# A change to a kernel

A Trainium2 kernel in raw Bass. Each change is traced through the code before it is run; then its result is given, and at the end why.

## The inputs

The reference program's inputs, by name, type and shape:

~~~text
x: float32 [2, 1024, 512]
ctx_1024: float32 [2, 2048, 512]
g_xattn: float32 [1]
g_ffn: float32 [1]
L0_xattn_cos: float32 [2048, 32]
L0_xattn_sin: float32 [2048, 32]
L0_xattn_ln_lat_g: float32 [512]
L0_xattn_ln_lat_b: float32 [512]
L0_xattn_ln_ctx_g: float32 [512]
L0_xattn_ln_ctx_b: float32 [512]
L0_xattn_Wq: float32 [512, 1024]
L0_xattn_Wkv: float32 [512, 2048]
L0_xattn_Wo: float32 [1024, 512]
L0_xattn_bo: float32 [512]
L0_ffn_rhs: float32 [512, 512]
~~~

## The kernel

This version passes the check below. Parts that the changes do not touch are left out, as marked.

~~~python
from contextlib import ExitStack
import concourse.bass as bass
from concourse import mybir
F32 = mybir.dt.float32
F32R = mybir.dt.float32r
BF16 = mybir.dt.bfloat16
ALU = mybir.AluOpType
ACT = mybir.ActivationFunctionType
AX = mybir.AxisListType
P = 128
BATCH = 2
NQ = 1024
NS = 2048
DIM = 512
HEADS = 16
DHEAD = 64
HALF = DHEAD // 2
INNER = HEADS * DHEAD
KT = DIM // P
CH = 512
CT = CH // P
QCH = BATCH * NQ // CH
CCH = BATCH * NS // CH
QUADS = HEADS // 4
PAIRS = HEADS // 2
# ... lines 26 to 31 stand in the diff
CLIP_HIGH = 59874.14171519782
INT8_MAX = 127.0
ROUND = 12582912.0
def flamingo_kernel(
    nc: bass.Bass,
    x: bass.AP,
    context: bass.AP,
    g_xattn: bass.AP,
    g_ffn: bass.AP,
    cos_t: bass.AP,
    sin_t: bass.AP,
    affines: bass.AP,
    wq: bass.AP,
    wkv: bass.AP,
    wo: bass.AP,
    bo: bass.AP,
    rhs_t: bass.AP,
    out: bass.AP,
):
# ... lines 51 to 58 stand in the diff
        ident = sb("ident", [P, P])
        ident_bf = sb("ident_bf", [P, P], BF16)
        ones = sb("ones", [P, P])
        eps_col = sb("eps_col", [P, 1])
        gates = sb("gates", [P, 2])
        gate_tanh = sb("gate_tanh", [P, 2])
        with ExitStack() as early:
# ... lines 66 to 68 left out
            tok = esb("tok", [P, KT, CH])
        k_st = [sb("k_st0", [P, 2, NS], F32R)]
        q_st = [sb("q_st0", [P, 2, NQ], F32R)]
        v_st = [sb("v_st0", [P, STEPS, P])]
        o_raw = sb("o_raw", [P, NQ])
        o_out = sb("o_out", [P, NQ])
        kqv_in = [sem(f"kqv_in{i}") for i in range(2)]
        v_stored = [sem(f"v_stored{i}") for i in range(CT)]
        def load_pair(sp, slot, b, quad, j, pair):
            for a in range(2):
                for part in range(2):
                    for half in range(2):
                        row = a * DHEAD + half * HALF
                        sp.dma_start(k_st[slot][row:row + HALF, part, :].bitcast(F32),
                                     k_scr[b, quad, 2 * part + half, bass.ds((j + a) * HALF, HALF), :]
                                     ).then_inc(kqv_in[slot], 16)
            sp.dma_start(q_st[slot][:, :, :].bitcast(F32),
                         q_scr[b, bass.ds(pair * P, P), :, :]).then_inc(kqv_in[slot], 16)
            sp.dma_start(v_st[slot][:, :, :],
                         v_scr[bass.ds(b * NS, NS), bass.ds(pair * P, P)].rearrange("(t p) d -> p t d", p=P)
                         ).then_inc(kqv_in[slot], 16)
        with ExitStack() as stage:
            projections(nc, stage, x, context, cos_t, sin_t, affines, wq, wkv, q_scr, k_scr, v_scr,
                        ident, ident_bf, ones, eps_col, g_xattn, g_ffn, gates, gate_tanh, w_stage, raw, tok, load_pair,
                        v_stored)
        with ExitStack() as scratch:
# ... lines 95 to 97 left out
            diag = ssb("diag", [P, KT, P])
            bo_row = ssb("bo_row", [P, DIM])
        late = Late(sb, sem, o_raw, o_out)
        ends = PairEnds(late, sum_scr, rec_scr, o_scr)
        with ExitStack() as stage:
            attention(nc, stage, load_pair, k_st, q_st, v_st, kqv_in, v_stored, late, ends, gate_tanh, wo, bo, rhs_t,
                      rhs_raw, rhs_int, diag, bo_row, o_scr, ident, ident_bf, ones)
        with ExitStack() as stage:
            output(nc, stage, x, o_scr, out, late, ends, gate_tanh, ident_bf, eps_col)
class Late:
    def __init__(self, sb, sem, o_raw, o_out):
        self.o_in = sb("o_in", [P, 2, OT, P])
        self.o_hi = sb("o_hi", [P, 2, OT, P], F32R)
        self.wo_hi = sb("wo_hi", [P, OT, DIM], F32R)
        self.wo_lo = sb("wo_lo", [P, OT, DIM], F32R)
        self.rhs_qt = sb("rhs_qt", [P, KT, DIM], BF16)
        self.scale_row = sb("scale_row", [P, DIM])
        self.bo_gated = sb("bo_gated", [P, DIM])
# ... lines 116 to 179 stand in the diff
    def sb(name, shape, dt=F32):
        return ctx.enter_context(nc.sbuf_tensor(name, shape, dt))
    def ps(name, shape, dt=F32):
        return ctx.enter_context(nc.psum_tensor(name, shape, dt))
    def sem(name):
        return ctx.enter_context(nc.semaphore(name))
    return sb, ps, sem
def split_product(pe, acc, stationary, moving, waits=((), (), ())):
    terms = [(s, m) for a, b in ((0, 0), (1, 0), (0, 1))
             for s, m in zip(stationary[a], moving[b], strict=True)]
    for n, (s, m) in enumerate(terms):
# ... lines 191 to 193 left out
        last = pe.matmul(acc, s, m, start=(n == 0), stop=(n == len(terms) - 1))
    return last
def projections(nc, ctx, x, context, cos_t, sin_t, affines, wq, wkv, q_scr, k_scr, v_scr,
                ident, ident_bf, ones, eps_col, g_xattn, g_ffn, gates, gate_tanh, w_stage, raw, tok, load_pair,
                v_stored):
    sb, ps, sem = tools(nc, ctx)
# ... lines 200 to 207 left out
    tok_hi = sb("tok_hi", [P, 2, KT, CH], F32R)
    tok_lo = sb("tok_lo", [P, 2, KT, CH], F32R)
    wkv_hi = sb("wkv_hi", [P, KT, 2 * INNER], F32R)
    QSLOT = 4
    with ExitStack() as latents_only:
# ... lines 213 to 215 left out
        q_hi = lsb("q_hi", [P, QSLOT, CH], F32R)
# ... lines 217 to 250 left out
    CHUNK = (slice(0, CT), moments_made, meanvar_made, std_made, rstd_made, normed)
# ... lines 252 to 281 left out
    def slot_read(eng, n):
        if isinstance(n, int) and n < 2:
            return
        if isinstance(n, int) and n < QCH + 2:
            eng.wait_ge(q_summed, MT * (n - 1))
        else:
            eng.wait_ge(k_summed, QUADS * (n - QCH - 1))
    block = ctx.enter_context(nc.Block())
    @block.sync
    def _(sp):
# ... lines 292 to 295 left out
        def load_rope(c, slot, s0):
            if not isinstance(c, int) or c >= 2:
                sp.wait_ge(k_rotated, 2 * QUADS * (c - 1))
            for f, table in enumerate((cos_t, sin_t)):
                for j in range(4):
                    sp.dma_start(rope[j * HALF:(j + 1) * HALF, slot, f, :],
                                 table[:, bass.ds(s0, CH)]).then_inc(rope_in[slot], 16)
        def load_stage(w):
# ... lines 304 to 310 left out
            if w < 2:
                for k in range(2):
                    row = (2 * w + k) * P
                    sp.dma_start(w_stage[:, s, k * INNER:(k + 1) * INNER], wq[row:row + P, :]).then_inc(stage_in[s], 16)
            else:
                row = (w - 2) * P
                for k in range(2):
                    sp.dma_start(w_stage[:, s, k * INNER:(k + 1) * INNER],
                                 wkv[row:row + P, k * INNER:(k + 1) * INNER]).then_inc(stage_in[s], 16)
# ... lines 320 to 348 left out
        def store_v(c, t, tok0):
            sp.wait_ge(v_copied, CT * c + t + 1)
            sp.dma_start(v_scr[bass.ds(tok0 + t * P, P), :], v_out[:, t, :]).then_inc(v_stored[t], 16)
        def store_k(c, quad, b, s0, part):
# ... lines 353 to 355 left out
            for half in range(2):
                sp.dma_start(k_scr[b, quad, 2 * part + half, :, bass.ds(s0, CH)],
                             t[:, s, half, :].bitcast(F32)).then_inc(k_stored[s], 16)
        def context_chunk(c, slot, ahead, order=IN_TURN):
            b, s0, tok0 = sp.snap(c // 4), sp.snap((c % 4) * CH), sp.snap(c * CH)
            for what, j in order:
# ... lines 362 to 367 left out
                before = order[order.index(("v", j)) - 1]
# ... lines 369 to 393 left out
    def _(pool):
        pool.memset(ident[:, :], 0.0).then_inc(consts_set, 1)
        pool.memset(ident_bf[:, :], 0.0).then_inc(consts_set, 1)
        pool.memset(ones[:, :], 1.0).then_inc(consts_set, 1)
# ... lines 398 to 414 left out
    def _(act):
        def split_weight(w):
# ... lines 417 to 419 left out
            act.activation(dst, w_stage[:, s, :], ACT.Copy).then_inc(w_hi_made, 1)
        def sqrt(p, part=CHUNK):
# ... lines 422 to 424 left out
        def affine(n):
# ... lines 426 to 428 left out
            for k in range(KT):
                act.wait_ge(turned, KT * n + k + 1)
                act.activation(tok[:, k, :], turn_ps[:, k, :], ACT.Identity, bias=gains[:, which + 1, k:k + 1],
                               scale=gains[:, which, k:k + 1]).then_inc(affine_made, 1)
        act.dma_start(gates[:, 0:1], g_xattn.broadcast_to((P, 1))).then_inc(gates_in, 16)
        act.dma_start(gates[:, 1:2], g_ffn.broadcast_to((P, 1))).then_inc(gates_in, 16)
# ... lines 435 to 446 left out
        for n in range(QCH):
            for m in range(MT):
# ... lines 449 to 452 left out
                act.activation(q_hi[:, g % QSLOT, :], proj_ps[:, g % 4, :], ACT.Copy).then_inc(q_hi_made, 1)
# ... lines 454 to 463 left out
        def context_chunk(c, slot, ahead, order=IN_TURN):
            if ahead:
                sqrt(last_pass(c + QCH + 1))
            for what, j in order:
                if what == "k":
# ... lines 469 to 475 left out
                    act.activation(k_raw[:, j % 2, :, :], banks(what, j, order), ACT.Copy).then_inc(k_copied, 1)
# ... lines 477 to 480 left out
                act.activation(v_out[:, j, :], banks(what, j, order), ACT.Copy).then_inc(v_copied, 1)
# ... lines 482 to 490 left out
    def _(dve):
        def measure(n, slot, p, again, part=CHUNK):
# ... lines 493 to 499 left out
            for t in range(CT)[tiles]:
                last = dve.bn_stats(moments[:, t, :], raw[:, slot, t, :])
            last.then_inc(moments_made, 1)
            dve.wait_ge(moments_made, p + 1)
            dve.memset(spacer[:, :], 0.0)
            for t in range(CT)[tiles]:
                last = dve.bn_aggr(meanvar[:, t, :], moments[:, t, :])
            last.then_inc(meanvar_made, 1)
        def chunk_turn(n):
            return n // 2 + 1
        def normalise(slot, p, part=CHUNK):
            tiles, _, _, std_made, rstd_made, normed = part
            dve.wait_ge(std_made, p + 1)
            dve.reciprocal(rstd[:, tiles], std[:, tiles]).then_inc(rstd_made, 1)
            dve.wait_ge(rstd_made, p + 1)
            for t in range(CT)[tiles]:
                last = dve.tensor_scalar(raw[:, slot, t, :], raw[:, slot, t, :], meanvar[:, t, 0:1],
                                         rstd[:, t:t + 1], ALU.subtract, ALU.mult)
            last.then_inc(normed, 1)
        def tok_split(n, slot):
            slot_read(dve, n)
            for half in range(2):
                rows = slice(half * KT // 2, (half + 1) * KT // 2)
                dve.wait_ge(affine_made, KT * n + rows.stop)
                last = dve.tensor_copy(tok_hi[:, slot, rows, :], tok[:, rows, :])
            last.then_inc(tok_hi_made, 1)
# ... lines 526 to 554 left out
        def context_chunk(c, slot, ahead):
# ... lines 556 to 559 left out
            for j in range(QUADS):
# ... lines 561 to 563 left out
                for f, made in ((0, k_cos), (1, k_sin)):
                    last = dve.tensor_tensor(made[:, :, :], k_raw[:, s, :, :],
                                             rope[:, slot, f:f + 1, :].broadcast_to((P, 2, CH)), ALU.mult)
                last.then_inc(k_turning, 1)
# ... lines 568 to 571 left out
                dve.tensor_tensor(k_rot[:, s, 1, :], k_cos[:, 1, :], k_sin[:, 0, :], ALU.add).then_inc(k_rotated, 1)
# ... lines 573 to 589 left out
    def _(pe):
        def turn(n, slot):
# ... lines 592 to 598 left out
            for k in range(KT):
                if not isinstance(n, int) or n >= 1:
                    pe.wait_ge(affine_made, KT * (n - 1) + k + 1)
                for t in range(FRONT_TILES if parted else 0, CT):
                    last = pe.transpose(turn_ps[:, k, t * P:(t + 1) * P], raw[:, slot, t, k * P:(k + 1) * P],
                                        ident[:, :])
                last.then_inc(turned, 1)
# ... lines 606 to 608 left out
        for n in range(QCH):
            slot = n % 2
            for m in range(MT):
# ... lines 612 to 614 left out
                last = split_product(
# ... lines 616 to 619 left out
                last.then_inc(q_summed, 1)
                if m == (4 if n == 0 else 3):
                    turn(n + 1, 1 - slot)
        pe.wait_ge(w_hi_made, 6)
        pe.wait_ge(wkv_lo_made, 4)
        def context_chunk(c, slot, ahead, order=IN_TURN):
            for what, j in order:
                if what == "k":
                    if order is K_AHEAD and j == 3:
                        pe.wait_ge(affine_made, KT * (QCH + CCH))
                    elif not (isinstance(c, int) and c == 0 and j == 0):
                        pe.wait_ge(k_copied, QUADS * c + j)
                    for half in range(2):
                        if isinstance(c, int) and c == 0 and j == 0:
                            pe.wait_ge(q_lo_made, QCH * MT - 1 + half)
                        cols = (2 * j + half) * P
                        last = split_product(
                            pe, banks(what, j, order)[:, half, :],
                            [[w[:, k, cols:cols + P] for k in range(KT)] for w in (wkv_hi, wkv_lo)],
                            [[t[:, slot, k, :] for k in range(KT)] for t in (tok_hi, tok_lo)],
                            [[(tok_hi_made, c + QCH + 1)], [], [(tok_lo_made, c + QCH + 1)]])
                    last.then_inc(k_summed, 1)
                    continue
                if not (isinstance(c, int) and c == 0 and j == 0) and not (order is K_AHEAD and j == 3):
                    pe.wait_ge(v_copied, CT * c + j)
                for half in range(2):
                    cols = INNER + half * CH
                    last = split_product(
                        pe, banks(what, j, order)[:, half, :],
                        [[t[:, slot, k, j * P:(j + 1) * P] for k in range(KT)] for t in (tok_hi, tok_lo)],
                        [[w[:, k, cols:cols + CH] for k in range(KT)] for w in (wkv_hi, wkv_lo)])
                last.then_inc(v_summed, 1)
                if j == 1 and ahead:
                    turn(c + QCH + 1, 1 - slot)
        context_chunk(0, 0, True)
        with pe.Fori(0, CCH // 2 - 1) as i:
            for slot in (1, 0):
                context_chunk(2 * i + 2 - slot, slot, True)
        context_chunk(CCH - 1, 1, False, K_AHEAD)
# ... lines 659 to 678 stand in the diff
    clipped = sem("clipped")
    added = sem("added")
    valued = sem("valued")
    summed = sem("summed")
    bo_in = sem("bo_in")
# ... lines 684 to 688 left out
    diag_made = sem("diag_made")
    rhs_turned = sem("rhs_turned")
    rhs_copied = sem("rhs_copied")
    row_made = sem("row_made")
    row_copied = sem("row_copied")
# ... lines 694 to 700 stand in the diff
        body(0, 0)
        body(1, 1)
        with eng.Fori(1, ALLPAIRS // 2 - 1) as i:
            for slot in range(2):
                body(2 * i + slot, slot)
        body(ALLPAIRS - 2, 0)
        body(ALLPAIRS - 1, 1)
    block = ctx.enter_context(nc.Block())
    @block.sync
    def _(sp):
# ... lines 711 to 718 stand in the diff
        sp.dma_start(rhs_raw[:, :, :], rhs_t.rearrange("(t p) k -> p t k", p=P)).then_inc(rhs_in, 16)
        for w in range(WO_PIECES):
            if w == 1:
                load(1, 1, 0, 1)
            if w:
                sp.wait_ge(wo_lo_made, w)
# ... lines 725 to 858 stand in the diff
            if k in (3, 5, 7, 9):
                t = (k - 3) // 2
                if t == 0:
                    dve.wait_ge(rhs_in, 16)
                dve.tensor_reduce(rhs_amax[:, t:t + 1], rhs_raw[:, t, :], AX.X, ALU.max,
                                  apply_absolute_value=True).then_inc(rhs_step, 1)
            if k == 11:
                dve.wait_ge(rhs_step, KT)
                dve.tensor_scalar(rhs_scale[:, :], rhs_amax[:, :], 1e-12, 1.0 / INT8_MAX, ALU.max,
                                  ALU.mult).then_inc(rhs_step, 1)
                dve.wait_ge(rhs_step, KT + 1)
                dve.reciprocal(rhs_inv[:, :], rhs_scale[:, :]).then_inc(rhs_step, 1)
            if k in range(12, 12 + 3 * KT):
                op, t = divmod(k - 12, KT)
                row = rhs_raw[:, t, :]
                dve.wait_ge(rhs_step, KT + 2 if op == 0 else KT + 3 + (op - 1) * KT + t)
                if op == 0:
                    made = dve.tensor_scalar(row, row, rhs_inv[:, t:t + 1], ROUND, ALU.mult, ALU.add)
                elif op == 1:
                    made = dve.tensor_scalar(row, row, ROUND + INT8_MAX, ROUND - INT8_MAX, ALU.min, ALU.max)
# ... lines 879 to 910 stand in the diff
        pool.wait_ge(bo_in, 16)
        pool.tensor_scalar(late.bo_gated[:, :], bo_row[:, :], gate_tanh[:, 0:1], None, ALU.mult)
        for w in range(WO_PIECES):
            rows = slice(2 * w, 2 * w + 2)
            pool.wait_ge(wo_hi_made, w + 1)
            pool.tensor_tensor(late.wo_lo[:, rows, :], wo_raw[:, :, :], late.wo_hi[:, rows, :].bitcast(F32),
                               ALU.subtract).then_inc(wo_lo_made, 1)
def output(nc, ctx, x, o_scr, out, late, ends, gate_tanh, ident_bf, eps_col):
    sb, ps, sem = tools(nc, ctx)
    TILES = BATCH * NQ // P
    TPB = NQ // P
    DEPTH = 5
    PEELED = TPB
    LAST = ALLPAIRS - 1
# ... lines 925 to 965 left out
    def first(t, k=1):
        return isinstance(t, int) and t < k
    def is_last(t):
        return isinstance(t, int) and t == TILES - 1
    def there(t):
        return not isinstance(t, int) or 0 <= t < TILES
    def all_turns(eng, turn):
        for t in range(PEELED):
            turn(t, [(t - k) % 2 for k in range(DEPTH + 1)])
        with eng.Fori(PEELED // 2, TILES // 2) as i:
            for j in range(2):
                turn(2 * i + j, [(j - k) % 2 for k in range(DEPTH + 1)])
        for t in range(TILES, TILES + DEPTH):
            turn(t, [(t - k) % 2 for k in range(DEPTH + 1)])
    def mid_slot(eng, t):
        return t % 4 if isinstance(t, int) else eng.snap(t % 4)
    block = ctx.enter_context(nc.Block())
    @block.sync
    def _(sp):
        def load_x(t, s, row):
            if not first(t, 2):
                sp.wait_ge(biased, t - 1)
            sp.dma_start(x_in[:, s, :], x[bass.ds(row, P), :]).then_inc(x_loaded[s], 16)
        def turn(t, slots):
            b, col, row = sp.snap(t // TPB), sp.snap((t % TPB) * P), sp.snap((t - 1) * P)
            s = slots[0]
            if there(t) and not first(t, 2):
                sp.wait_ge(o_lo_made, t - 1)
                sp.dma_start(late.o_in[:, s, :, :],
                             o_scr[b, :, bass.ds(col, P)].rearrange("(k p) n -> p k n", p=P)
# ... lines 996 to 1007 stand in the diff
    @block.tensor
    def _(pe):
        def turn(t, slots):
            terms = []
            if there(t - 1):
                s = slots[1]
                pe.wait_ge(late.o_hi_made, t)
                if not first(t - 1, 2):
# ... lines 1016 to 1018 left out
            def attend(part):
                for n in part:
                    last = pe.matmul(wo_ps[:, slots[1], :], *terms[n], start=(n == 0), stop=(n == 3 * OT - 1))
                return last
            if terms:
                attend(range(0, 2 * OT))
            if there(t - 3):
                s = slots[3]
                pe.wait_ge(int_made, t - 2)
                if not first(t - 3, 2):
                    pe.wait_ge(qt_copied, t - 4)
                for k in range(KT):
                    last = pe.transpose(turn_ps[:, s, k, :], y_int[:, s, k * P:(k + 1) * P], ident_bf[:, :])
                last.then_inc(int_turned, 1)
# ... lines 1033 to 1035 left out
            if there(t - 3):
                pe.wait_ge(qt_copied, t - 2)
                if not first(t - 3, 2):
                    pe.wait_ge(z_made, t - 4)
                for k in range(KT):
                    last = pe.matmul(ffn_ps[:, s, :], y_qt[:, s, k, :], late.rhs_qt[:, k, :],
                                     start=(k == 0), stop=(k == KT - 1))
                last.then_inc(multiplied, 1)
        all_turns(pe, turn)
    @block.scalar
    def _(act):
        def turn(t, slots):
            if there(t) and not first(t):
# ... lines 1049 to 1052 left out
                act.activation(late.o_hi[:, s, :, :], late.o_in[:, s, :, :], ACT.Copy).then_inc(late.o_hi_made, 1)
# ... lines 1054 to 1057 left out
            if there(t - 3):
# ... lines 1059 to 1062 left out
                act.activation(y_qt[:, s, :, :], turn_ps[:, s, 0:KT, :], ACT.Copy).then_inc(qt_copied, 1)
            if there(t - 5):
                s = slots[5]
                row = act.snap((t - 5) * P)
# ... lines 1067 to 1072 left out
    def _(dve):
        def measure(t, slots):
# ... lines 1075 to 1079 left out
            dve.scalar_tensor_tensor(out=x_mid[:, s4, :], in0=wo_ps[:, s, :], scalar=gate_tanh[:, 0:1],
                                     in1=x_bias[:, s, :], op0=ALU.mult, op1=ALU.add).then_inc(mid_made, 1)
# ... lines 1082 to 1087 left out
        def finish(t, slots):
            s, s4 = slots[4], mid_slot(dve, t - 4)
            dve.wait_ge(multiplied, t - 3)
            if not first(t - 4, 2):
                dve.wait_ge(res_made, t - 5)
            dve.scalar_tensor_tensor(out=z[:, s, :], in0=ffn_ps[:, s, :], scalar=lgate[:, s4, :],
                                     in1=late.scale_row[:, :], op0=ALU.mult, op1=ALU.mult).then_inc(z_made, 1)
        def quantise(t, slots):
# ... lines 1096 to 1098 left out
            dve.reciprocal(rstd[:, :], std[:, s, :]).then_inc(chain, 1)
# ... lines 1100 to 1108 left out
            dve.reciprocal(linv[:, :], lscale[:, :]).then_inc(chain, 1)
            dve.wait_ge(chain, base + 6)
            dve.tensor_scalar(y_round[:, :], y[:, :], linv[:, 0:1], ROUND, ALU.mult, ALU.add).then_inc(chain, 1)
# ... lines 1112 to 1114 left out
            dve.wait_ge(chain, base + 8)
            if not first(t - 2, 2):
                dve.wait_ge(int_turned, t - 3)
            dve.tensor_scalar(y_int[:, s, :], y_clip[:, :], ROUND, None, ALU.subtract).then_inc(int_made, 1)
        def turn(t, slots):
# ... lines 1120 to 1126 stand in the diff
            if there(t - 2):
                quantise(t, slots)
            if ending:
                finish(t, slots)
        all_turns(dve, turn)
    @block.gpsimd
    def _(pool):
        def turn(t, slots):
# ... lines 1135 to 1139 left out
            if there(t - 1):
                s = slots[1]
                pool.wait_ge(x_loaded[s], 16 * ((t - 1) // 2 + 1))
                if not first(t - 1, 2):
                    pool.wait_ge(mid_made, t - 2)
                pool.tensor_tensor(x_bias[:, s, :], x_in[:, s, :], late.bo_gated[:, :], ALU.add).then_inc(biased, 1)
            if there(t - 4):
                s, s4 = slots[4], mid_slot(pool, t - 4)
                pool.wait_ge(z_made, t - 3)
                if not first(t - 4, 2) and not is_last(t - 4):
                    pool.wait_ge(res_stored[s], 16 * ((t - 4) // 2))
                pool.tensor_tensor(last_res[:, :] if is_last(t - 4) else res[:, s, :], z[:, s, :], x_mid[:, s4, :],
                                   ALU.add).then_inc(res_made, 1)
            if isinstance(t, int) and t == 5:
                for half in range(2):
                    ends.normalise(pool, LAST, half)
        all_turns(pool, turn)
# ... lines 1157 to 1188 left out
~~~

## The check

Each version is built for the chip and then run in the instruction-level simulator with its race detector on. The run must end, and the outputs must be finite and agree with the reference within bounds. A version can fail by a data race, a semaphore race, a deadlock, NaN or inf, wrong values, a read of memory that it has not written, or a refusal by the build. The simulator fills memory that was never written with NaN and refuses most reads of bytes that still belong to an earlier tile. The race detector takes semaphore waits and drains, with what follows from them, as order. Queue order serves between TensorE's matmuls and transposes, except in the row-tile case below; on another engine it does not order a compute instruction's write after an earlier compute instruction's read, whatever the distance. It also counts as data races, when nothing orders them, two engines on one PSUM bank and 32-partition quadrant, reads included; two matmuls from different row tiles of one tiling mode into one bank and quadrant; and two Pool instructions in which different Q7 cores both read or both write the same 16 partitions, the cores being counted from each operand's start partition. A wait on an engine's compute instruction covers its earlier compute instructions. Most reads of SBUF or PSUM bytes last written under another tensor's name are refused, padding included.

## Change 1, to the kernel above

~~~diff
--- before.py
+++ after.py
@@ -26,6 +26,7 @@
 ALLPAIRS = BATCH * PAIRS
 STEPS = NS // P
 OT = INNER // P
+SUM_ROWS = P // 4
 EPS = 1e-5
 SCALE = DHEAD**-0.5
 CLIP_LOW = 1.670170079024566e-05
@@ -51,8 +52,8 @@
     q_scr = nc.dram_tensor("q_scr", (BATCH, INNER, 2, NQ), F32, kind="Internal").ap()
     k_scr = nc.dram_tensor("k_scr", (BATCH, QUADS, 4, P, NS), F32, kind="Internal").ap()
     v_scr = nc.dram_tensor("v_scr", (BATCH * NS, INNER), F32, kind="Internal").ap()
-    sum_scr = nc.dram_tensor("sum_scr", (ALLPAIRS, 2, NQ), F32, kind="Internal").ap()
-    rec_scr = nc.dram_tensor("rec_scr", (ALLPAIRS, 2, NQ), F32, kind="Internal").ap()
+    sum_scr = nc.dram_tensor("sum_scr", (ALLPAIRS, 2, 4, CH), F32, kind="Internal").ap()
+    rec_scr = nc.dram_tensor("rec_scr", (ALLPAIRS, 2, 2, CH), F32, kind="Internal").ap()
     o_scr = nc.dram_tensor("o_scr", (BATCH, INNER, NQ), F32, kind="Internal").ap()
     with ExitStack() as ctx:
         sb, _, sem = tools(nc, ctx)
@@ -116,64 +117,68 @@
         self.o_raw = o_raw
         self.o_out = o_out
         self.recip = sb("recip", [P, NQ])
-        self.sum_row = sb("sum_row", [P, NQ])
-        self.sum_sq = sb("sum_sq", [P, 2, NQ // P])
-        self.rec_sq = sb("rec_sq", [P, 2, NQ // P])
+        self.sum_row = sb("sum_row", [P, CH])
+        self.sum_sq = sb("sum_sq", [P, 2, 4, CH // P])
+        self.sum_both = sb("sum_both", [P, 2, 2, CH // P])
+        self.rec_sq = sb("rec_sq", [P, 2, 2, CH // P])
         self.o_loaded = [sem(f"o_loaded{i}") for i in range(2)]
         self.o_hi_made = sem("o_hi_made3")
         self.sum_copied = sem("sum_copied")
         self.sum_stored = sem("sum_stored")
-        self.sum_in = sem("sum_in")
+        self.sum_in = [sem(f"sum_in{i}") for i in range(2)]
+        self.sum_joined = sem("sum_joined")
         self.rec_made = sem("rec_made")
-        self.rec_stored = sem("rec_stored")
-        self.rec_in = sem("rec_in")
+        self.rec_stored = [sem(f"rec_stored{i}") for i in range(2)]
+        self.rec_in = [sem(f"rec_in{i}") for i in range(2)]
         self.o_copied = sem("o_copied")
         self.o_made = sem("o_made")
-        self.o_stored = sem("o_stored")
+        self.o_stored = [sem(f"o_stored{i}") for i in range(2)]
 class PairEnds:
     def __init__(self, late, sum_scr, rec_scr, o_scr):
         self.late, self.sum_scr, self.rec_scr, self.o_scr = late, sum_scr, rec_scr, o_scr
-    def store_sums(self, sp, n):
+    def store_sums(self, sp, n, half):
         late = self.late
-        sp.wait_ge(late.sum_copied, n + 1)
-        sp.dma_start(self.sum_scr[n], late.sum_row[0:P:DHEAD, :]).then_inc(late.sum_stored, 16)
-    def load_sums(self, sp, n):
+        sp.wait_ge(late.sum_copied, 2 * n + half + 1)
+        sp.dma_start(self.sum_scr[n, half], late.sum_row[0:P:SUM_ROWS, :]).then_inc(late.sum_stored, 16)
+    def load_sums(self, sp, n, half):
         late = self.late
-        sp.wait_ge(late.sum_stored, 16 * (n + 1))
-        sp.dma_start(late.sum_sq[:, :, :], self.sum_scr[n].rearrange("a (p j) -> p a j", p=P)
-                     ).then_inc(late.sum_in, 16)
-    def store_reciprocals(self, sp, n):
+        sp.wait_ge(late.sum_stored, 16 * (2 * n + half + 1))
+        sp.dma_start(late.sum_sq[:, half, :, :], self.sum_scr[n, half].rearrange("g (p j) -> p g j", p=P)
+                     ).then_inc(late.sum_in[half], 16)
+    def store_reciprocals(self, sp, n, half):
         late = self.late
-        sp.wait_ge(late.rec_made, n + 1)
-        sp.dma_start(self.rec_scr[n].rearrange("a (p j) -> p a j", p=P), late.rec_sq[:, :, :]
-                     ).then_inc(late.rec_stored, 16)
-    def load_reciprocals(self, sp, n):
+        sp.wait_ge(late.rec_made, 2 * n + half + 1)
+        sp.dma_start(self.rec_scr[n, half].rearrange("a (p j) -> p a j", p=P), late.rec_sq[:, half, :, :]
+                     ).then_inc(late.rec_stored[half], 16)
+    def load_reciprocals(self, sp, n, half):
         late = self.late
-        sp.wait_ge(late.rec_stored, 16 * (n + 1))
+        sp.wait_ge(late.rec_stored[half], 16 * (n + 1))
         for a in range(2):
-            sp.dma_start(late.recip[a * DHEAD:(a + 1) * DHEAD, :],
-                         self.rec_scr[n, a:a + 1, :].broadcast_to((DHEAD, NQ))).then_inc(late.rec_in, 16)
-    def fetch_reciprocals(self, sp, n):
-        for step in (self.store_sums, self.load_sums, self.store_reciprocals, self.load_reciprocals):
-            step(sp, n)
-    def store_output(self, sp, n, b, pair):
+            sp.dma_start(late.recip[a * DHEAD:(a + 1) * DHEAD, half * CH:(half + 1) * CH],
+                         self.rec_scr[n, half, a:a + 1, :].broadcast_to((DHEAD, CH))).then_inc(late.rec_in[half], 16)
+    def store_output(self, sp, n, half, b, pair):
         late = self.late
-        sp.wait_ge(late.o_made, 2 * (n + 1))
-        sp.dma_start(self.o_scr[b, bass.ds(pair * P, P), :], late.o_out[:, :]).then_inc(late.o_stored, 16)
-    def reciprocals(self, dve, n):
+        cols = slice(half * CH, (half + 1) * CH)
+        sp.wait_ge(late.o_made, 2 * n + half + 1)
+        sp.dma_start(self.o_scr[b, bass.ds(pair * P, P), cols], late.o_out[:, cols]
+                     ).then_inc(late.o_stored[half], 16)
+    def reciprocals(self, dve, n, half):
         late = self.late
-        dve.wait_ge(late.sum_in, 16 * (n + 1))
+        turn = 2 * n + half
+        dve.wait_ge(late.sum_in[half], 16 * (n + 1))
+        dve.tensor_tensor(late.sum_both[:, half, :, :], late.sum_sq[:, half, 0:2, :], late.sum_sq[:, half, 2:4, :],
+                          ALU.add).then_inc(late.sum_joined, 1)
+        dve.wait_ge(late.sum_joined, turn + 1)
         if not isinstance(n, int) or n >= 1:
-            dve.wait_ge(late.rec_stored, 16 * n)
-        dve.reciprocal(late.rec_sq[:, :, :], late.sum_sq[:, :, :]).then_inc(late.rec_made, 1)
+            dve.wait_ge(late.rec_stored[half], 16 * n)
+        dve.reciprocal(late.rec_sq[:, half, :, :], late.sum_both[:, half, :, :]).then_inc(late.rec_made, 1)
     def normalise(self, eng, n, half):
         late = self.late
-        cols = slice(half * NQ // 2, (half + 1) * NQ // 2)
-        if half == 0:
-            eng.wait_ge(late.rec_in, 32 * (n + 1))
-            eng.wait_ge(late.o_copied, n + 1)
-            if not isinstance(n, int) or n >= 1:
-                eng.wait_ge(late.o_stored, 16 * n)
+        cols = slice(half * CH, (half + 1) * CH)
+        eng.wait_ge(late.rec_in[half], 32 * (n + 1))
+        eng.wait_ge(late.o_copied, 2 * n + half + 1)
+        if not isinstance(n, int) or n >= 1:
+            eng.wait_ge(late.o_stored[half], 16 * n)
         eng.tensor_tensor(late.o_out[:, cols], late.o_raw[:, cols], late.recip[:, cols], ALU.mult
                           ).then_inc(late.o_made, 1)
 def tools(nc, ctx):
@@ -659,20 +664,25 @@
 def attention(nc, ctx, load_pair, k_st, q_st, v_st, kqv_in, v_stored, late, ends, gate_tanh, wo, bo, rhs_t,
               rhs_raw, rhs_int, diag, bo_row, o_scr, ident, ident_bf, ones):
     sb, ps, sem = tools(nc, ctx)
-    PSLOT = 4
+    BATCH_UNITS = 4
+    UNITS = 2 * STEPS
+    BATCHES = UNITS // BATCH_UNITS
+    HALF_BATCHES = BATCHES // 2
+    BANKS = 3
+    ADDS = 2 * HALF_BATCHES - 1
     k_st.append(sb("k_st1", [P, 2, NS], F32R))
     q_st.append(sb("q_st1", [P, 2, NQ], F32R))
     v_st.append(sb("v_st1", [P, STEPS, P]))
-    prob = sb("prob", [P, PSLOT, 2, NQ])
-    prob_sum = sb("prob_sum", [P, 2, 2, NQ])
+    prob = sb("prob", [P, 2, BATCH_UNITS, 2 * CH])
+    prob_sum = sb("prob_sum", [P, 2, 2, 2, CH])
     wo_raw = sb("wo_raw", [P, 2, DIM])
     rhs_amax = sb("rhs_amax", [P, KT])
     rhs_scale = sb("rhs_scale", [P, KT])
     rhs_inv = sb("rhs_inv", [P, KT])
-    score_ps = ps("score_ps", [P, 2, 2, NQ // 2])
-    value_ps = ps("value_ps", [P, NQ])
-    sum_ps = ps("sum_ps", [P, NQ])
-    rhs_ps = sum_ps[:, :].bitcast(BF16).rearrange("p (k t c) -> p k t c", k=KT, t=KT)
+    score_ps = ps("score_ps", [P, BANKS, 2, CH])
+    value_ps = ps("value_ps", [P, CH])
+    sum_ps = ps("sum_ps", [P, CH])
+    rhs_ps = sum_ps[:, :].bitcast(BF16).rearrange("p (k t c) -> p k t c", k=KT // 2, t=KT)
     row_ps = sum_ps[:, 0:DIM]
     scored = sem("scored")
     exped = sem("exped")
@@ -694,7 +704,7 @@
     KQV = 16 * 10
     TERMS = ((0, 0), (1, 0), (0, 1))
     WO_PIECES = OT // 2
-    WO_STEPS = (3, 9, 11, 13)
+    WO_BATCHES = (1, 3, 4, 5)
     def first(n, k=1):
         return isinstance(n, int) and n < k
     def all_pairs(eng, body):
@@ -711,8 +721,22 @@
         def load(n, slot, b, pair):
             quad, j = sp.snap(pair // 2), sp.snap((pair % 2) * 2)
             if not first(n, 2):
-                sp.wait_ge(valued, STEPS * (n - 1))
+                sp.wait_ge(valued, BATCHES * (n - 1))
             load_pair(sp, slot, b, quad, j, pair)
+        def after(n, where, before, loading=None):
+            ends.store_sums(sp, n, 0)
+            ends.load_sums(sp, n, 0)
+            if before is not None:
+                ends.store_output(sp, n - 1, 1, *before)
+            ends.store_reciprocals(sp, n, 0)
+            ends.load_reciprocals(sp, n, 0)
+            if loading is not None:
+                load(n + 2, *loading)
+            ends.store_sums(sp, n, 1)
+            ends.load_sums(sp, n, 1)
+            ends.store_output(sp, n, 0, *where)
+            ends.store_reciprocals(sp, n, 1)
+            ends.load_reciprocals(sp, n, 1)
         for s in range(CT):
             sp.wait_ge(v_stored[s], 16 * CCH)
         sp.dma_start(bo_row[:, :], bo.broadcast_to((P, DIM))).then_inc(bo_in, 16)
@@ -725,134 +749,150 @@
             sp.dma_start(wo_raw[:, :, :],
                          wo[2 * w * P:(2 * w + 2) * P, :].rearrange("(t p) n -> p t n", p=P)).then_inc(wo_in, 16)
         for n in range(2):
-            load(n + 2, n, 0, n + 2)
-            ends.fetch_reciprocals(sp, n)
-            ends.store_output(sp, n, 0, n)
+            after(n, (0, n), (0, n - 1) if n else None, (n, 0, n + 2))
         with sp.Fori(1, ALLPAIRS // 2 - 1) as i:
             for slot in range(2):
                 n = 2 * i + slot
-                load(n + 2, slot, sp.snap((n + 2) // PAIRS), sp.snap((n + 2) % PAIRS))
-                ends.fetch_reciprocals(sp, n)
-                ends.store_output(sp, n, sp.snap(n // PAIRS), sp.snap(n % PAIRS))
-        sp.wait_ge(late.o_stored, 16 * (ALLPAIRS - 2))
+                here, last, ahead = [(sp.snap((n + d) // PAIRS), sp.snap((n + d) % PAIRS)) for d in (0, -1, 2)]
+                after(n, here, last, (slot,) + ahead)
+        n = ALLPAIRS - 2
+        after(n, (BATCH - 1, PAIRS - 2), (BATCH - 1, PAIRS - 3))
+        for half in range(2):
+            sp.wait_ge(late.o_stored[half], 16 * PAIRS)
         for t in range(2):
             sp.dma_start(late.o_in[:, t, :, :],
                          o_scr[0, :, t * P:(t + 1) * P].rearrange("(k p) n -> p k n", p=P)).then_inc(late.o_loaded[t], 16)
-        ends.fetch_reciprocals(sp, ALLPAIRS - 2)
-        ends.store_output(sp, ALLPAIRS - 2, BATCH - 1, PAIRS - 2)
+        ends.store_sums(sp, n + 1, 0)
+        ends.load_sums(sp, n + 1, 0)
+        ends.store_output(sp, n, 1, BATCH - 1, PAIRS - 2)
     @block.tensor
     def _(pe):
-        def scores(n, slot, s):
-            if s == 0:
+        def scores(n, slot, b):
+            if b == 0:
                 pe.wait_ge(kqv_in[slot], KQV * (n // 2 + 1))
-            for half in range(2):
-                g = 2 * (STEPS * n + s) + half
-                if not (first(n) and s == 0):
-                    pe.wait_ge(exped, g - 1)
-                cols = slice(half * 512, (half + 1) * 512)
+            for u in range(b * BATCH_UNITS, (b + 1) * BATCH_UNITS):
+                half, s = divmod(u, STEPS)
+                cols = slice(half * CH, (half + 1) * CH)
+                if u >= BANKS:
+                    pe.wait_ge(exped, UNITS * n + u - BANKS + 1)
+                elif not first(n):
+                    pe.wait_ge(exped, UNITS * n - (UNITS - 1 - u) % BANKS)
                 for t, (k_part, q_part) in enumerate(TERMS):
                     for a in range(2):
                         rows = slice(a * DHEAD, (a + 1) * DHEAD)
-                        last = pe.matmul(score_ps[:, half, a, :], k_st[slot][rows, k_part, s * P:(s + 1) * P],
+                        last = pe.matmul(score_ps[:, u % BANKS, a, :], k_st[slot][rows, k_part, s * P:(s + 1) * P],
                                          q_st[slot][rows, q_part, cols], start=(t == 0), stop=(t == len(TERMS) - 1))
                 last.then_inc(scored, 1)
-        def values(n, slot, s):
-            g = STEPS * n + s
-            pe.wait_ge(clipped, g + 1)
-            if s == 0 and not first(n):
-                pe.wait_ge(late.o_copied, n)
-            for half in range(2):
-                cols = slice(half * 512, (half + 1) * 512)
+        def values(n, slot, b):
+            pe.wait_ge(clipped, BATCHES * n + b + 1)
+            if b % HALF_BATCHES == 0 and not (first(n) and b == 0):
+                pe.wait_ge(late.o_copied, 2 * n + b // HALF_BATCHES)
+            for i in range(BATCH_UNITS):
+                s = (b * BATCH_UNITS + i) % STEPS
                 for a in range(2):
                     rows = slice(a * DHEAD, (a + 1) * DHEAD)
-                    last = pe.matmul(value_ps[rows, cols], v_st[slot][:, s, rows], prob[:, s % PSLOT, a, cols],
+                    last = pe.matmul(value_ps[rows, :], v_st[slot][:, s, rows], prob[:, b % 2, i, a * CH:(a + 1) * CH],
                                      start=(s == 0), stop=(s == STEPS - 1))
             last.then_inc(valued, 1)
-        def sums(n, slot):
-            pe.wait_ge(added, (STEPS - 1) * (n + 1))
-            if not first(n):
-                pe.wait_ge(late.sum_copied, n)
+        def sums(n, half):
+            pe.wait_ge(added, ADDS * (2 * n + half + 1))
+            if not (first(n) and half == 0):
+                pe.wait_ge(late.sum_copied, 2 * n + half)
+            if first(n, 2) and not first(n) and half == 0:
                 pe.wait_ge(row_copied, 1)
-            for half in range(2):
-                cols = slice(half * 512, (half + 1) * 512)
+            for j in range(2):
                 for a in range(2):
-                    last = pe.matmul(sum_ps[a * DHEAD:(a + 1) * DHEAD, cols], ones[:, 0:DHEAD],
-                                     prob_sum[:, slot, a, cols], start=True, stop=True)
+                    row = (2 * j + a) * SUM_ROWS
+                    last = pe.matmul(sum_ps[row:row + SUM_ROWS, :], ones[:, 0:SUM_ROWS], prob_sum[:, half, j, a, :],
+                                     start=True, stop=True)
             last.then_inc(summed, 1)
+        def turn_rhs(part):
+            pe.wait_ge(late.sum_copied, 2)
+            if part == 0:
+                pe.wait_ge(rhs_step, KT + 2 + 3 * KT)
+            else:
+                pe.wait_ge(rhs_copied, 1)
+            for k in range(KT // 2):
+                for t in range(KT):
+                    rows = slice((part * KT // 2 + k) * P, (part * KT // 2 + k + 1) * P)
+                    last = pe.transpose(rhs_ps[:, k, t, :], rhs_int[:, t, rows], ident_bf[:, :])
+            last.then_inc(rhs_turned, 1)
+        def spread_scales():
+            pe.wait_ge(diag_made, KT)
+            pe.wait_ge(rhs_copied, 2)
+            for t in range(KT):
+                last = pe.matmul(row_ps[:, t * P:(t + 1) * P], ones[:, :], diag[:, t, :], start=True, stop=True)
+            last.then_inc(row_made, 1)
         def pair(n, slot):
-            scores(n, slot, 0)
-            if not first(n):
-                values(n - 1, 1 - slot, STEPS - 1)
-            for s in range(1, STEPS):
-                scores(n, slot, s)
-                values(n, slot, s - 1)
-                if s == 2 and not first(n):
-                    sums(n - 1, 1 - slot)
-                if isinstance(n, int) and n == 1 and s == 9:
-                    pe.wait_ge(rhs_step, KT + 2 + 3 * KT)
-                    pe.wait_ge(late.sum_copied, 1)
-                    for k in range(KT):
-                        for t in range(KT):
-                            last = pe.transpose(rhs_ps[:, k, t, :], rhs_int[:, t, k * P:(k + 1) * P], ident_bf[:, :])
-                    last.then_inc(rhs_turned, 1)
-                if isinstance(n, int) and n == 1 and s == 12:
-                    pe.wait_ge(diag_made, KT)
-                    pe.wait_ge(rhs_copied, 1)
-                    for t in range(KT):
-                        last = pe.matmul(row_ps[:, t * P:(t + 1) * P], ones[:, :], diag[:, t, :], start=True, stop=True)
-                    last.then_inc(row_made, 1)
+            for b in range(BATCHES):
+                scores(n, slot, b)
+                if b >= 1:
+                    values(n, slot, b - 1)
+                elif not first(n):
+                    values(n - 1, 1 - slot, BATCHES - 1)
+                if b == 1 and not first(n):
+                    sums(n - 1, 1)
+                if b == HALF_BATCHES + 1:
+                    sums(n, 0)
+                if isinstance(n, int) and n == 1 and b in (2, 3):
+                    turn_rhs(b - 2)
+                if isinstance(n, int) and n == 1 and b == 4:
+                    spread_scales()
         all_pairs(pe, pair)
-        values(ALLPAIRS - 1, 1, STEPS - 1)
+        values(ALLPAIRS - 1, 1, BATCHES - 1)
         sums(ALLPAIRS - 1, 1)
     @block.scalar
     def _(act):
-        def exps(n, s):
-            for half in range(2):
-                g = STEPS * n + s
-                cols = slice(half * 512, (half + 1) * 512)
-                act.wait_ge(scored, 2 * g + half + 1)
-                if not (first(n) and s < PSLOT):
-                    act.wait_ge(valued, g - PSLOT + 1)
-                    behind = max(s - PSLOT, 1) if s >= PSLOT else s - PSLOT + 1
-                    act.wait_ge(added, (STEPS - 1) * n + behind)
-                act.activation(prob[:, s % PSLOT, :, cols], score_ps[:, half, :, :], ACT.Exp, scale=SCALE).then_inc(exped, 1)
-        def copy_values(n):
-            act.wait_ge(valued, STEPS * (n + 1))
+        def exps(n, b):
+            for u in range(b * BATCH_UNITS, (b + 1) * BATCH_UNITS):
+                act.wait_ge(scored, UNITS * n + u + 1)
+                if u % BATCH_UNITS == 0 and not (first(n) and b < 2):
+                    act.wait_ge(valued, BATCHES * n + b - 1)
+                    act.wait_ge(added, ADDS * (2 * n + (b - 2) // HALF_BATCHES) + 2 * ((b - 2) % HALF_BATCHES) + 1)
+                act.activation(prob[:, b % 2, u % BATCH_UNITS, :], score_ps[:, u % BANKS, :, :], ACT.Exp, scale=SCALE
+                               ).then_inc(exped, 1)
+        def copy_values(n, half):
+            act.wait_ge(valued, BATCHES * n + HALF_BATCHES * (half + 1))
             if not first(n):
-                act.wait_ge(late.o_made, 2 * n)
-            act.activation(late.o_raw[:, :], value_ps[:, :], ACT.Copy).then_inc(late.o_copied, 1)
-        def copy_sums(n):
-            act.wait_ge(summed, n + 1)
-            if not first(n):
-                act.wait_ge(late.sum_stored, 16 * n)
+                act.wait_ge(late.o_made, 2 * n + half - 1)
+            act.activation(late.o_raw[:, half * CH:(half + 1) * CH], value_ps[:, :], ACT.Copy).then_inc(late.o_copied, 1)
+        def copy_sums(n, half):
+            act.wait_ge(summed, 2 * n + half + 1)
+            if not (first(n) and half == 0):
+                act.wait_ge(late.sum_stored, 16 * (2 * n + half))
             act.activation(late.sum_row[:, :], sum_ps[:, :], ACT.Copy).then_inc(late.sum_copied, 1)
+        def copy_rhs(part):
+            act.wait_ge(rhs_turned, part + 1)
+            act.activation(late.rhs_qt[:, part * KT // 2:(part + 1) * KT // 2, :], rhs_ps, ACT.Copy).then_inc(rhs_copied, 1)
         def pair(n, slot):
-            exps(n, 0)
-            if not first(n):
-                copy_values(n - 1)
-            for s in range(1, STEPS):
-                exps(n, s)
-                if s == 3 and not first(n):
-                    copy_sums(n - 1)
-                if isinstance(n, int) and n == 0 and s in WO_STEPS:
-                    w = WO_STEPS.index(s)
+            for b in range(BATCHES):
+                if b == 1 and not first(n):
+                    copy_values(n - 1, 1)
+                if b == HALF_BATCHES + 1:
+                    copy_values(n, 0)
+                if b == 2 and not first(n):
+                    copy_sums(n - 1, 1)
+                if b == HALF_BATCHES + 2:
+                    copy_sums(n, 0)
+                if isinstance(n, int) and n == 1 and b in (3, 4):
+                    copy_rhs(b - 3)
+                if isinstance(n, int) and n == 1 and b == 5:
+                    act.wait_ge(row_made, 1)
+                    act.activation(late.scale_row[:, :], row_ps, ACT.Copy).then_inc(row_copied, 1)
+                exps(n, b)
+                if isinstance(n, int) and n == 0 and b in WO_BATCHES:
+                    w = WO_BATCHES.index(b)
                     act.wait_ge(wo_in, 16 * (w + 1))
                     act.activation(late.wo_hi[:, 2 * w:2 * w + 2, :], wo_raw[:, :, :], ACT.Copy).then_inc(wo_hi_made, 1)
-                if isinstance(n, int) and n == 0 and s == 14:
+                if isinstance(n, int) and n == 0 and b == 7:
                     act.wait_ge(rhs_step, KT + 1)
                     for t in range(KT):
                         act.activation(diag[:, t, :], ident[:, :], ACT.Copy, scale=rhs_scale[:, t:t + 1]).then_inc(diag_made, 1)
-                if isinstance(n, int) and n == 1 and s == 11:
-                    act.wait_ge(rhs_turned, 1)
-                    act.activation(late.rhs_qt[:, :, :], rhs_ps, ACT.Copy).then_inc(rhs_copied, 1)
-                if isinstance(n, int) and n == 1 and s == 14:
-                    act.wait_ge(row_made, 1)
-                    act.activation(late.scale_row[:, :], row_ps, ACT.Copy).then_inc(row_copied, 1)
         all_pairs(act, pair)
         act.wait_ge(late.o_loaded[0], 16)
         act.activation(late.o_hi[:, 0, :, :], late.o_in[:, 0, :, :], ACT.Copy).then_inc(late.o_hi_made, 1)
-        copy_values(ALLPAIRS - 1)
-        copy_sums(ALLPAIRS - 1)
+        copy_values(ALLPAIRS - 1, 1)
+        copy_sums(ALLPAIRS - 1, 1)
     @block.vector
     def _(dve):
         def quantise_rhs(k):
@@ -879,32 +919,39 @@
                 else:
                     made = dve.tensor_scalar(rhs_int[:, t, :], row, ROUND, None, ALU.subtract)
                 made.then_inc(rhs_step, 1)
-        def add_probs(n, slot, s):
-            dve.wait_ge(clipped, STEPS * n + s + 1)
-            total = prob_sum[:, slot, :, :]
-            if s == 1:
-                if not first(n, 2):
-                    dve.wait_ge(summed, n - 1)
-                dve.tensor_tensor(total, prob[:, 0, :, :], prob[:, 1, :, :], ALU.add).then_inc(added, 1)
-            else:
-                dve.wait_ge(added, (STEPS - 1) * n + s - 1)
-                dve.tensor_tensor(total, total, prob[:, s % PSLOT, :, :], ALU.add).then_inc(added, 1)
+        def clip(n, b):
+            tile = prob[:, b % 2, :, :]
+            dve.wait_ge(exped, UNITS * n + (b + 1) * BATCH_UNITS)
+            dve.tensor_scalar(tile, tile, CLIP_LOW, CLIP_HIGH, ALU.max, ALU.min).then_inc(clipped, 1)
+        def add_probs(n, b):
+            half, part = divmod(b, HALF_BATCHES)
+            total = prob_sum[:, half, :, :, :].rearrange("p j a c -> p j (a c)")
+            halves = [prob[:, b % 2, j:j + 2, :] for j in (0, 2)]
+            before = ADDS * (2 * n + half) + 2 * part - 1
+            dve.wait_ge(clipped, BATCHES * n + b + 1)
+            if part == 0:
+                if not first(n):
+                    dve.wait_ge(summed, 2 * (n - 1) + half + 1)
+                dve.tensor_tensor(total, halves[0], halves[1], ALU.add).then_inc(added, 1)
+                return
+            for j in range(2):
+                dve.wait_ge(added, before + j)
+                dve.tensor_tensor(total, total, halves[j], ALU.add).then_inc(added, 1)
         def pair(n, slot):
-            for s in range(STEPS):
-                tile = prob[:, s % PSLOT, :, :]
-                dve.wait_ge(exped, 2 * (STEPS * n + s) + 2)
-                dve.tensor_scalar(tile, tile, CLIP_LOW, CLIP_HIGH, ALU.max, ALU.min).then_inc(clipped, 1)
-                behind = 0 if isinstance(n, int) and n == ALLPAIRS - 1 else 1
-                if s == 0 and not first(n):
-                    add_probs(n - 1, 1 - slot, STEPS - 1)
-                if s >= 1 + behind:
-                    add_probs(n, slot, s - behind)
-                if s == 6 and not first(n):
-                    ends.reciprocals(dve, n - 1)
-                if s in (10, 13) and not first(n):
-                    ends.normalise(dve, n - 1, s // 13)
-                if first(n, 2):
-                    quantise_rhs(STEPS * n + s)
+            for b in range(BATCHES):
+                clip(n, b)
+                add_probs(n, b)
+                if b == 7 and not (isinstance(n, int) and n == ALLPAIRS - 1):
+                    ends.reciprocals(dve, n, 0)
+                if b == 1 and not first(n):
+                    ends.normalise(dve, n - 1, 0)
+                if b == 3 and not first(n):
+                    ends.reciprocals(dve, n - 1, 1)
+                if b == 5 and not first(n):
+                    ends.normalise(dve, n - 1, 1)
+                if first(n):
+                    for k in range(3):
+                        quantise_rhs(3 * b + k)
         all_pairs(dve, pair)
     @block.gpsimd
     def _(pool):
@@ -996,12 +1043,18 @@
                              ).then_inc(late.o_loaded[s], 16)
             if there(t - 1):
                 load_x(t - 1, slots[1], row)
-            if isinstance(t, int) and t in (1, 2, 4, 5):
-                {1: ends.store_sums, 2: ends.load_sums, 4: ends.store_reciprocals,
-                 5: ends.load_reciprocals}[t](sp, LAST)
+            if isinstance(t, int) and t == 1:
+                ends.store_sums(sp, LAST, 1)
+            if isinstance(t, int) and t == 2:
+                ends.load_sums(sp, LAST, 1)
+            if isinstance(t, int) and t in (4, 5):
+                for half in range(2):
+                    (ends.store_reciprocals if t == 4 else ends.load_reciprocals)(sp, LAST, half)
             if isinstance(t, int) and t == TPB - 1:
-                ends.store_output(sp, LAST, BATCH - 1, PAIRS - 1)
-                sp.wait_ge(late.o_stored, 16 * ALLPAIRS)
+                for half in range(2):
+                    ends.store_output(sp, LAST, half, BATCH - 1, PAIRS - 1)
+                for half in range(2):
+                    sp.wait_ge(late.o_stored[half], 16 * ALLPAIRS)
         all_turns(sp, turn)
         for s in range(2):
             sp.wait_ge(res_stored[s], 16 * TILES // 2)
@@ -1120,7 +1173,8 @@
             if there(t - 2):
                 measure(t, slots)
             if isinstance(t, int) and t == 3:
-                ends.reciprocals(dve, LAST)
+                for half in range(2):
+                    ends.reciprocals(dve, LAST, half)
             ending = isinstance(t, int) and t == TILES + 1
             if there(t - 4) and not ending:
                 finish(t, slots)
~~~

### Trace

1. Diff, hunk by hunk.
- Constants: `SUM_ROWS` = 32.
- DRAM: `sum_scr` becomes (16, 2, 4, 512) and `rec_scr` (16, 2, 2, 512).
- `Late`/`PairEnds`: `sum_row`, `sum_sq`, `sum_both`, `rec_sq`; `sum_in`, `rec_stored`, `rec_in`, `o_stored` are split by half; `sum_joined` is new; every step takes a half.
- `attention` head: `prob` [P,2,4,1024], `prob_sum` [P,2,2,2,512], `score_ps` three slots of two banks, `value_ps` and `sum_ps` one bank each, `rhs_ps` halved.
- Sync: `after` orders the transfers of a pair; the tail changes.
- Tensor, scalar, vector: work goes in 8 batches of 4 units; BATCHES = 8, UNITS = 32, ADDS = 7.
- `output`: the last pair's transfers and reciprocals go by half.

2. Space. `score_ps` is 3·2·2 KiB = 6 banks, plus 1 plus 1, which is 8 banks, the whole of PSUM. Each score, value and sum matmul output is 512 fp32, one bank. `prob` stays at 8192 floats and `prob_sum` at 4096; `sum_row` shrinks by 2 KiB and the small squares grow by under 200 bytes, so SBUF does not grow.

3. Score slots. For u >= 3 the wait is `UNITS * n + u - BANKS + 1`, so unit u-3, same slot, has been read. Does it wrap correctly, since 32 is not a multiple of 3? u=0 waits 32n-1: unit 30, slot 0. u=1 waits 32n: unit 31, slot 1. u=2 waits 32n-2: unit 29, slot 2. All match. The two row tiles a=0 and a=1 go to different banks, so row tiles never meet in one bank.

4. Probability slots. `exps` at batch b waits `valued` >= 8n+b-1, so batch b-2 is consumed by PE. The `added` wait for b=0, n=1 is 7·(2-1)+2·2+1 = 12; batch 6 of pair 0 is half 1, part 2, whose adds end at 7+5 = 12. For b=1 it is 14, for b=4 it is 14n+5, for b=5 14n+7. All cover batch b-2. Only the first unit waits, but later units follow on the same queue after that wait, and it covers the whole slot. Clip is behind `valued`, because `values` waits `clipped`. Activation output [P,1024] from [P,2,512] has equal counts; the earlier `rhs_qt` copy also paired different ranks, and the addresses run in the same order.

5. Adds. Part 0 sums units 0,1 with 2,3 into j=0,1 and waits `summed` >= 2(n-1)+half+1, which is the PE read of the same `prob_sum` half one pair earlier. Part 1 waits 7·(2n+half)+1, then +2: each in-place add follows its predecessor's increment. Part 3 ends at 7. The `"p j a c -> p j (a c)"` layout matches `prob`'s a·CH columns.

6. Sums. Rows (2j+a)·32 are 0, 32, 64, 96, with a 32-column stationary operand over 128 rows. The Trainium skill, in TensorE Part 3, names 0/32/64/96 as the output starts of column tiles, and its PSUM page makes the quadrants of a bank independent, so four `start=True` are safe. All 128 partitions of `sum_ps` are written before `copy_sums` reads them. The store takes partitions 0,32,64,96 as g = 2j+a; adding `0:2` to `2:4` joins j=0 with j=1 for each a. p·4+j element order is the same on load and store, so the reciprocals return in column order.

7. `value_ps`, now shared by both halves. b=4 waits `o_copied` >= 2n+1 and b=0 waits 2n: the preceding half was copied. `copy_values(n, half)` waits `valued` >= 8n+4(half+1) and `o_made` >= 2n+half-1, the earlier use of that `o_raw` half. Counts close.

8. `sum_ps` reuse in pair 1. `sums(0,1)` runs at b=1; `turn_rhs(0)` at b=2 waits `sum_copied` 2. Part 1 waits `rhs_copied` 1, the row matmuls wait 2, and `sums(1,0)` at b=5 waits `row_copied`. Four rows of 128 bf16 by two fill one bank exactly. `quantise_rhs` now gets k = 0..23; the last needed is 12+12-1 = 23, so `rhs_step` reaches 18 in pair 0.

9. Can PE and ACT block each other? In pair n, b=1: ACT's `copy_values(n-1,1)` needs `values(n-1,7)`, queued in PE's b=0. PE's unit 7 needs the exp of unit 4, which needs only that copy and work already queued. At b=2 ACT's `copy_sums(n-1,1)` needs the PE sums queued at b=1. At b=5 `copy_values(n,0)` needs `values(n,3)` from PE's b=4 and `normalise(n-1,0)`, on DVE's b=1. In pair 1, `copy_rhs` at b=3 and 4 and the row copy at b=5 each follow a PE action at the end of the batch before. No cycle appears.

10. DVE and SP. `reciprocals(n,0)` at b=7 needs `sums` at b=5, the copy at ACT's b=6, and SP at the start of `after(n)`. SP is there once `after(n-1)` ends, which needs DVE's b=3 of pair n. In `after(n-1)`, `load(n+1)` waits `valued` 8n, reached in PE's b=0 of pair n, and stands after `load_reciprocals(n-1,0)`; so DVE's b=1 `normalise` is fed first. `store_sums(n-1,1)` follows ACT's b=2, and b=3's reciprocal follows that. `store_output(n-1,0)` needs o_made 2n-1 from b=1. In pair 0, SP leaves the weight pieces after `wo_lo_made` 3, made from ACT's batch 4. The order closes.

11. Write-after-read on the small buffers, since the DVE queue is no cover. `sum_both` is rewritten in pair n+1 after `sum_in[half]`; that load follows `store_reciprocals(n, half)`'s wait on `rec_made`, so the old read is finished. The same wait protects `sum_sq`. `rec_sq` waits `rec_stored[half]`. `recip` half 0 is rewritten after `store_output(n-1,0)`, half 1 after `store_output(n-1,1)` inside `after(n)`; both waited on `o_made`. `o_out` waits `o_stored[half]`.

12. Semaphore sharing. `sum_stored` serves both halves, but each load waits before the next store is issued. `o_stored[half]` >= 128 in the tail: could later stores stand in for earlier ones? Each `normalise` waits for the preceding store of its half, so increments are chained and 128 means pairs 0 to 7, all of batch 0, which is all that `o_scr[0]` needs.

13. Tail. SP finishes `after(14)`, loads `o_in`, stores and loads half 0 of pair 15, then stores (14,1) at `o_made` 30, from DVE's b=5 of pair 15. DVE skips `reciprocals(15,0)` at b=7 and does both halves at t=3 of `output`, after SP's t=2 load. `sum_joined` and `rec_made` continue at 31 and 32. Pool's t=5 `normalise` waits `rec_in` 512 for each half, `o_copied` 32 and `o_stored` 240; SP stores at t=7, before batch 1's first tile at t=8. Some `output` lines are left out, but none of these counts rests on them.

14. Weighing. No fault was found. The riskiest new access is the three-slot `score_ps` wrapping across pairs, closed by `UNITS * n - (UNITS - 1 - u) % BANKS`. Next is the reused `sum_both`, closed by the `rec_made` to `sum_in` chain. What remains is an unseen build limit. The forecast is a pass.

Verdict before the run: it passes the check (chance of passing: 86 in 100).

### Result

The version passed the check. It also gave the right result on a Trainium2 chip.

## Why change 1 passed

A near version failed with a semaphore race:

~~~text
SemaphoreRace: SP (I-7406) waits for semaphore $159 rec_stored >= 496, which can be met by SP (I-7398) (incremented it to 496) and also by SP (I-7400) (incremented it to 512): on hardware the wait may pass after either.
~~~

From that version to this one:

~~~diff
--- before.py
+++ after.py
@@ -126,9 +126,9 @@
         self.sum_copied = sem("sum_copied")
         self.sum_stored = sem("sum_stored")
-        self.sum_in = sem("sum_in")
+        self.sum_in = [sem(f"sum_in{i}") for i in range(2)]
         self.sum_joined = sem("sum_joined")
         self.rec_made = sem("rec_made")
-        self.rec_stored = sem("rec_stored")
-        self.rec_in = sem("rec_in")
+        self.rec_stored = [sem(f"rec_stored{i}") for i in range(2)]
+        self.rec_in = [sem(f"rec_in{i}") for i in range(2)]
         self.o_copied = sem("o_copied")
         self.o_made = sem("o_made")
@@ -145,16 +145,16 @@
         sp.wait_ge(late.sum_stored, 16 * (2 * n + half + 1))
         sp.dma_start(late.sum_sq[:, half, :, :], self.sum_scr[n, half].rearrange("g (p j) -> p g j", p=P)
-                     ).then_inc(late.sum_in, 16)
+                     ).then_inc(late.sum_in[half], 16)
     def store_reciprocals(self, sp, n, half):
         late = self.late
         sp.wait_ge(late.rec_made, 2 * n + half + 1)
         sp.dma_start(self.rec_scr[n, half].rearrange("a (p j) -> p a j", p=P), late.rec_sq[:, half, :, :]
-                     ).then_inc(late.rec_stored, 16)
+                     ).then_inc(late.rec_stored[half], 16)
     def load_reciprocals(self, sp, n, half):
         late = self.late
-        sp.wait_ge(late.rec_stored, 16 * (2 * n + half + 1))
+        sp.wait_ge(late.rec_stored[half], 16 * (n + 1))
         for a in range(2):
             sp.dma_start(late.recip[a * DHEAD:(a + 1) * DHEAD, half * CH:(half + 1) * CH],
-                         self.rec_scr[n, half, a:a + 1, :].broadcast_to((DHEAD, CH))).then_inc(late.rec_in, 16)
+                         self.rec_scr[n, half, a:a + 1, :].broadcast_to((DHEAD, CH))).then_inc(late.rec_in[half], 16)
     def store_output(self, sp, n, half, b, pair):
         late = self.late
@@ -166,15 +166,15 @@
         late = self.late
         turn = 2 * n + half
-        dve.wait_ge(late.sum_in, 16 * (turn + 1))
+        dve.wait_ge(late.sum_in[half], 16 * (n + 1))
         dve.tensor_tensor(late.sum_both[:, half, :, :], late.sum_sq[:, half, 0:2, :], late.sum_sq[:, half, 2:4, :],
                           ALU.add).then_inc(late.sum_joined, 1)
         dve.wait_ge(late.sum_joined, turn + 1)
         if not isinstance(n, int) or n >= 1:
-            dve.wait_ge(late.rec_stored, 16 * (turn - 1))
+            dve.wait_ge(late.rec_stored[half], 16 * n)
         dve.reciprocal(late.rec_sq[:, half, :, :], late.sum_both[:, half, :, :]).then_inc(late.rec_made, 1)
     def normalise(self, eng, n, half):
         late = self.late
         cols = slice(half * CH, (half + 1) * CH)
-        eng.wait_ge(late.rec_in, 32 * (2 * n + half + 1))
+        eng.wait_ge(late.rec_in[half], 32 * (n + 1))
         eng.wait_ge(late.o_copied, 2 * n + half + 1)
         if not isinstance(n, int) or n >= 1:
~~~

The delicate place is the last pair's tail in `output`. At t == 4, `for half in range(2)` issues `store_reciprocals` for LAST = 15 twice. The half-1 store waits only on `rec_made`, so both DMAs can be in flight. At t == 5, `load_reciprocals` must know which store landed.

The passing code gives each half its own count: `sp.wait_ge(late.rec_stored[half], 16 * (n + 1))` needs 256 on each semaphore, and only that half's sixteenth store can supply it.

The near version counted both halves on one semaphore, so half 0 waited for 16 · 31 = 496. The message says I-7398 (496) or I-7400 (512) can satisfy I-7406. By the counts these are the two t == 4 stores, the 31st and 32nd on the semaphore, and the half-0 load's wait. Inside `after` the shared count was safe, because `load_reciprocals(sp, n, 0)` waits before half 1's store is issued.

The rule comes from the message. The Trainium skill's DMA page gives the same hazard on trn2: two in-flight DMAs sharing a semaphore can fill each other's count.

By the code, the shared `rec_in` had the same shape at t == 5 (992 for half 0, both halves' loads outstanding). Not run; the passing version splits it.

The trace in hindsight. No single step decided it. Step 13 came nearest: it walks the tail and gives `rec_in` 512 for each half, but never asks whether two reciprocal stores are outstanding together. Step 12, on sharing, examines only `sum_stored` and `o_stored`; step 14 ranks `score_ps` and `sum_both` as riskiest. The risk shown by the near run was therefore not argued.

False: step 13, "`o_copied` 32": half 0 waits for 31, half 1 for 32. Step 4's "Only the first unit waits" is loose rather than false: it holds of the `valued` and `added` waits, while every unit waits on `scored`.

The pass settles step 14's "unseen build limit", and step 13's left-out `output` lines.

To carry over. When a transfer is split into halves, check in the peeled tail as well as the loop whether both halves' DMAs can be in flight before the first wait; if so, a wait on one shared count for less than both halves' total does not name either half.
